# A change to a kernel

A Trainium2 kernel in Tile. Each change is traced through the code before it is run; then its result is given, and at the end why.

## The inputs

From the reference program:

~~~python
kernel_name = 'mk_xattn_ffn_d2_seqx_r4_0d2c97'
~~~

The reference program's inputs, by name, type and shape:

~~~text
x: float32 [4, 512, 256]
ctx_768: float32 [4, 1601, 192]
mask_BxS_bf1: bool [4, 512]
mask_BxS2_bf1: bool [4, 1601]
L0_xattn_Wq: float32 [256, 256]
L0_xattn_bq: float32 [256]
L0_xattn_Wk: float32 [192, 256]
L0_xattn_bk: float32 [256]
L0_xattn_Wv: float32 [192, 256]
L0_xattn_bv: float32 [256]
L0_xattn_Wo: float32 [256, 256]
L0_xattn_bo: float32 [256]
L0_ffn_Wg: float32 [256, 8]
L0_ffn_W11: float32 [8, 256, 512]
L0_ffn_W12: float32 [8, 256, 512]
L0_ffn_W2: float32 [8, 512, 256]
L1_xattn_Wq: float32 [256, 128]
L1_xattn_Wk: float32 [192, 128]
L1_xattn_Wv: float32 [192, 256]
L1_xattn_W_film_in: float32 [256, 512]
L1_xattn_b_film_in: float32 [512]
L1_xattn_W_film_out: float32 [256, 512]
L1_xattn_b_film_out: float32 [512]
L1_xattn_g_norm_in: float32 [256]
L1_xattn_b_norm_in: float32 [256]
L1_xattn_g_norm_out: float32 [256]
L1_xattn_b_norm_out: float32 [256]
L1_xattn_g_ffn: float32 [256]
L1_xattn_b_ffn: float32 [256]
L1_xattn_W1: float32 [256, 1024]
L1_xattn_b1: float32 [1024]
L1_xattn_W2: float32 [1024, 256]
L1_xattn_b2: float32 [256]
L1_xattn_log_dt: float32 [256]
L1_xattn_A_re: float32 [256, 64]
L1_xattn_A_im: float32 [256, 64]
L1_xattn_C_re: float32 [256, 64]
L1_xattn_C_im: float32 [256, 64]
L1_xattn_D_skip: float32 [256]
L1_xattn_mod_gate: float32 []
L1_ffn_Wq: float32 [16, 64, 256]
L1_ffn_Wk: float32 [16, 64, 256]
L1_ffn_Wv: float32 [8, 64, 256]
L1_ffn_Ws: float32 [16, 8, 256]
L1_ffn_Wd: float32 [16, 8, 256]
L1_ffn_Wo: float32 [8, 256, 64]
~~~

## The kernel

This version passes the check below. Parts that the changes do not touch are left out, as marked.

~~~python
import math
from contextlib import ExitStack
import numpy as np
import concourse.bass as bass
import concourse.tile as tile
from concourse import mybir
from concourse.masks import make_identity
from concourse._compat import with_exitstack
F32 = mybir.dt.float32
I32 = mybir.dt.int32
U8 = mybir.dt.uint8
AF = mybir.ActivationFunctionType
# ... lines 13 to 15 left out
P = 128
B, S, C = 4, 512, 256
NT = B * S // P
# ... lines 19 to 25 left out
AH, AD, AG = 16, 16, 4
CLAMP = 10000.0
FE, FI = 8, 512
XH, XD, TOPK = 4, 32, 32
# ... lines 30 to 33 left out
NS = 64
SH, SD, SE = 16, 64, 8
TWO_PI = 2.0 * math.pi
PI_IN = 3.1415925
MAGIC = 12582912.0
CW1 = 6.28125
CW2 = float(np.float32(round((TWO_PI - CW1) * 2**20) / 2**20))
CW3 = float(np.float32(TWO_PI - CW1 - CW2))
# ... lines 42 to 56 left out
    c0 = pool.tile([P, G], F32, name="c0", tag="c0")
    nc.sync.dma_start(c0, a["ctxT"][b, 0:P, :])
    c1 = pool.tile([CKV - P + 1, G], F32, name="c1", tag="c1")
# ... lines 60 to 62 left out
def attend(nc, tc, a, xr, ident, ones, evac, normalized, flag):
    NU = 26
    LEAD = 30
    with ExitStack() as st:
        wp = st.enter_context(tc.tile_pool(name="a_w", bufs=1))
        p1 = st.enter_context(tc.tile_pool(name="a_1", bufs=1))
        p2 = st.enter_context(tc.tile_pool(name="a_2", bufs=2))
        p3 = st.enter_context(tc.tile_pool(name="a_3", bufs=3))
# ... lines 71 to 160 left out
        def keys(b, e, n):
# ... lines 162 to 172 left out
            placed([kTs[gi % 4], kTs[gi % 4 + 1]], slice(o, o + wd), kc[:, :wd])
            yield
        def queries(b, e):
# ... lines 176 to 185 left out
            placed([qTs[gi % 4], qTs[gi % 4 + 1]], slice(0, S), qc)
# ... lines 187 to 191 left out
        def maxima_mm(gi, u, pair):
# ... lines 193 to 200 left out
            rows = {j: slice(32 * j, 32 * j + 32) for j in js}
# ... lines 202 to 240 left out
        def weights_mm(gi, c, pair, pT):
            wd = P if c < NG - 1 else GL
            for j in (2 * pair, 2 * pair + 1):
                rows = slice(32 * j, 32 * j + 32)
# ... lines 245 to 252 left out
                nc.scalar.activation(pT[:wd, j, :], pst[:wd, :], AF.Exp)
# ... lines 254 to 303 left out
        def output_rest(half):
            b, g = B - 1, AG - 1
            for i in range(2):
                q = slice((2 * half + i) * P, (2 * half + i + 1) * P)
# ... lines 308 to 314 left out
        def checked():
            m, low, one = [p3.tile([P, B * AG * 16], F32, name=n, tag="pT") for n in ("m", "low", "one")]
            nc.vector.tensor_reduce(m, mx.rearrange("p g q j n -> p (g q j) n"), AX.X, ALU.max)
            nc.vector.tensor_scalar(low, m, CLAMP, None, ALU.is_le)
            cnt = p1.tile([P, 2], F32, name="cnt")
            nc.vector.scalar_tensor_tensor(low, m, 104.0 - CLAMP, low, ALU.is_ge, ALU.mult, accum_out=cnt[:, 0:1])
            nc.vector.tensor_scalar(one, sums.rearrange("p g c -> p (g c)"), 0.5, None, ALU.is_ge)
# ... lines 322 to 330 left out
        for f in (queries_in(0), *heads_in(0, 0)):
            for _ in f:
                pass
        early[0] = False
        beside = (None for c in range(0, NG, 2) for _ in values(0, c))
        for s in range(0, LEAD, 2):
            x, y = s_unit(s), s_unit(s + 1)
            for _ in range(2):
                next(x), next(y)
            next(beside, None)
# ... lines 341 to 344 left out
        for _ in beside:
# ... lines 346 to 348 left out
        def step():
            while True:
# ... lines 351 to 354 left out
                if next(now[0], now) is None:
# ... lines 356 to 362 left out
        for t in range(n_steps + 40):
# ... lines 364 to 375 left out
            if gi < B * AG:
# ... lines 377 to 382 left out
                for _ in range(2):
                    if not lone[0] or pair == 0:
                        next(x), next(y, None)
# ... lines 386 to 391 left out
            if pair == 0 and t >= 4:
                g2, i2 = divmod(t - 4, NU)
                if g2 < B * AG:
                    gather(g2, i2 // 2, pTs.pop((g2, i2 // 2)))
                    if i2 // 2 == NG - 1:
# ... lines 397 to 400 left out
                        if g2 + 2 == B * AG:
                            at(t + 12, (None for qt in range(QT) for _ in output_most(qt)))
                        if g2 + 1 == B * AG:
                            at(t + 14, (None for half in range(2) for _ in output_rest(half)))
# ... lines 405 to 407 left out
            if pair == 1:
                step()
                if 1.8 * (len(todo) + len(due)) > (NU - i) / 2:
                    step()
            if gi >= B * AG:
                step()
        assert not todo and not late and not due and not now
def attend_any(nc, tc, a, xr, ident, ones, evac, normalized, to_channels):
    with ExitStack() as st:
        wp = st.enter_context(tc.tile_pool(name="g_w", bufs=1))
        p1 = st.enter_context(tc.tile_pool(name="g_1", bufs=1))
        p2 = st.enter_context(tc.tile_pool(name="g_2", bufs=2))
# ... lines 420 to 427 left out
        for j in range(4):
            nc.vector.tensor_copy(pick[:, j, :], ident[:, 32 * j + AD : 32 * j + AD + 1].to_broadcast([P, P]))
        spread = wp.tile([P, P], F32, name="spread")
        nc.vector.tensor_copy(
            spread.rearrange("p (j r) -> p j r", r=32),
            ident.rearrange("p (j r) -> p j r", r=32)[:, :, AD : AD + 1].to_broadcast([P, 4, 32]),
# ... lines 434 to 443 left out
        for b in range(B):
# ... lines 445 to 449 left out
            for c in range(NG):
                wd = P if c < NG - 1 else GL
                cols = slice(c * P, c * P + wd)
# ... lines 453 to 456 left out
            for g in range(AG):
                gi = b * AG + g
                cols = slice(g * P, (g + 1) * P)
# ... lines 460 to 471 left out
                for qt in range(QT):
                    for j in range(4):
                        rows = slice(32 * j, 32 * j + AD)
# ... lines 475 to 503 left out
                for c in range(NG):
                    wd = P if c < NG - 1 else GL
                    pT = p2.tile([P, 4, S], F32, name="pT", tag="pT")
                    for j in range(4):
                        rows = slice(32 * j, 32 * j + AD)
# ... lines 509 to 512 left out
                    nc.scalar.activation(pT[:wd], pT[:wd], AF.Exp)
                    for j in range(4):
                        vj = v[:wd, c, AG * g + j, :]
                        to = slice(32 * j, 32 * j + AD + 1)
                        nc.tensor.matmul(acc[to, :], vj, pT[:wd, j, :], start=(c == 0), stop=(c == NG - 1))
                for j in range(4):
                    to = slice(32 * j, 32 * j + AD + 1)
# ... lines 520 to 535 left out
        anynan = p1.tile([P, 1], I32, name="anynan")
        nc.vector.tensor_scalar(anynan, pn, 0.5, None, ALU.is_gt)
        for b in range(B):
            nc.vector.copy_predicated(
                oN[b], anynan.unsqueeze(2).to_broadcast([P, AG, S]), uni[:, b, :].unsqueeze(2).to_broadcast([P, AG, S])
# ... lines 541 to 548 left out
def second_any(nc, tc, a, xr, ctT, ident, normalized, to_channels):
    with ExitStack() as st:
        wp = st.enter_context(tc.tile_pool(name="h_w", bufs=1))
        p1 = st.enter_context(tc.tile_pool(name="h_1", bufs=1))
        p2 = st.enter_context(tc.tile_pool(name="h_2", bufs=2))
# ... lines 554 to 568 left out
        for b in range(B):
            c0 = p1.tile([P, G], F32, name="c0", tag="c0")
            nc.sync.dma_start(c0, a["ctxT"][b, 0:P, :])
            c1 = p1.tile([CKV - P, G], F32, name="c1", tag="c1")
            nc.sync.dma_start(c1, a["ctxT"][b, P:CKV, :])
            mrow = p1.tile([P, G], U8, name="mrow", tag="mrow")
# ... lines 575 to 594 left out
            for c in range(NG):
                w = P if c < NG - 1 else GL
                cols = slice(c * P, c * P + w)
# ... lines 598 to 601 left out
            for qt in range(QT):
                acc = p1.tile([P, G], F32, name="acc", tag="acc")
                for h in range(XH):
                    rows = slice(64 * (h % 2), 64 * (h % 2) + 64)
# ... lines 606 to 613 left out
                    top = p2.tile([P, TOPK], F32, name="top", tag="top")
                    left = p1.tile([P, G], F32, name="left", tag="left")
                    cur = sc
                    for r in range(TOPK // 8):
                        t8 = top[:, 8 * r : 8 * r + 8]
# ... lines 619 to 622 left out
                    nc.vector.tensor_scalar(nb, top[:, 0:1], -XSCALE, None, ALU.mult)
                    et = p2.tile([P, TOPK], F32, name="et", tag="et")
                    ssum = p2.tile([P, 1], F32, name="ssum", tag="ssum")
                    nc.scalar.activation(et, top, AF.Exp, bias=nb, scale=XSCALE, accum_out=ssum)
                    nc.scalar.activation(sc, sc, AF.Exp, bias=nb, scale=XSCALE)
# ... lines 628 to 651 left out
def kernel_body(ctx: ExitStack, tc: tile.TileContext, a: dict, out: bass.AP):
# ... lines 653 to 662 left out
    rev_i = const.tile([P, 8], I32, name="rev_i")
# ... lines 664 to 691 left out
    def normalize(dsts, srcs):
        mv, rs = ln_stats(srcs)
        for i, (d, s) in enumerate(zip(dsts, srcs)):
            nc.vector.tensor_scalar(d, s, mv[:, i, 0:1], rs[:, i : i + 1], ALU.subtract, ALU.mult)
    def normalized(srcs):
        got = [lnp.tile([P, C], F32, name="ln_x", tag="ln_x") for _ in srcs]
# ... lines 698 to 705 left out
    def top2_mask(pool, src, n, tag):
        def wide(v):
            return v.unsqueeze(2).to_broadcast([P, n, 8])
        rev_w = rev.unsqueeze(1).to_broadcast([P, n, 8])
        mask = pool.tile([P, n, 8], F32, name=f"{tag}_mask", tag=f"{tag}_mask")
        cur = src
        for k in range(2):
            top = pool.tile([P, n], F32, name=f"{tag}_top", tag=f"{tag}_top")
            nc.vector.tensor_reduce(top, cur, AX.X, ALU.max)
            t = pool.tile([P, n, 8], F32, name=f"{tag}_t", tag=f"{tag}_t")
            nc.vector.tensor_tensor(t, cur, wide(top), ALU.is_equal)
# ... lines 717 to 728 left out
    flag = const.tile([1, 1], I32, name="flag")
# ... lines 730 to 737 left out
    again = keep.tile([1, 1], I32, name="again")
    ctT = [keep.tile([P, 2, S], F32, name=f"ctT{b}", tag=f"ctT{b}") for b in range(B)]
    NBK = (2 * B * S + FE * (P - 1)) // P
    with ExitStack() as st:
        p1 = st.enter_context(tc.tile_pool(name="f_1", bufs=1))
        ps_1 = st.enter_context(tc.tile_pool(name="f_p1", bufs=1, space=PSUM))
        ps_2 = st.enter_context(tc.tile_pool(name="f_p2", bufs=2, space=PSUM))
        st.enter_context(tc.manual_schedule(engines={mybir.EngineType.PE, mybir.EngineType.DVE, mybir.EngineType.Activation}))
        tt, ts, stt = nc.vector.tensor_tensor, nc.vector.tensor_scalar, nc.vector.scalar_tensor_tensor
        def run(*gs):
            for g in gs:
                for _ in g:
                    pass
        turn, holding, held = [0], [], []
# ... lines 752 to 769 left out
        wg = p1.tile([P, 2, FE], F32, name="wg")
# ... lines 771 to 786 left out
            c0 = p1.tile([P, G], F32, name="c0", tag="c0")
            nc.sync.dma_start(c0, a["ctxT"][b, 0:P, :])
            c1 = p1.tile([CKV - P, G], F32, name="c1", tag="c1")
            nc.sync.dma_start(c1, a["ctxT"][b, P:CKV, :])
            mrow = p1.tile([P, G], U8, name="mrow", tag="mrow")
# ... lines 792 to 795 left out
        def queries2(b):
# ... lines 797 to 799 left out
            ts(neg, mv[:, :, 0], -1.0, None, ALU.mult)
            xl = [lnp.tile([P, C], F32, name="ln_x", tag="ln_x") for _ in srcs]
            for i, (d, x) in enumerate(zip(xl, srcs)):
                nc.scalar.activation(d, x, AF.Identity, bias=neg[:, i : i + 1])
                nc.scalar.activation(d, d, AF.Copy, scale=rs[:, i : i + 1])
# ... lines 805 to 817 left out
        def keys2(b, c):
            c0, c1, mrow = cs[b]
            kT = kTs[b, c] = (p_x if b % 2 else p1).tile([P, GQ], F32, name=f"xkT{c}", tag=f"xkT{c}")
            nc.gpsimd.memset(kT[:, G:], 0.0)
            for o, w in NKV:
                pk = bank([P, 512], "pk")
                nc.tensor.matmul(pk[:, :w], wk0[:, c, :], c0[:, o : o + w], start=True, stop=False)
                nc.tensor.matmul(pk[:, :w], wk1[:, c, :], c1[:, o : o + w], start=False, stop=True)
                def out(o=o, w=w, pk=pk):
                    nc.scalar.copy(kT[:, o : o + w], pk[:, :w])
                    if o + w == G:
                        for r in (XD, 64 + XD):
                            nc.gpsimd.tensor_scalar(
                                kT[r : r + 1, :G], mrow[r : r + 1, :], -1.0, BIG, ALU.add, ALU.mult
                            )
                            nc.gpsimd.memset(kT[r : r + 1, G:], -BIG)
                then(out)
                yield
        def values2(b):
            c0, c1, _ = cs[b]
            v = vs[b] = p_x.tile([P, NG, C], F32, name="xv", tag="xv", bufs=2)
            for c in range(0, NG, 2):
                pv = bank([P, 2, C], "pv")
                for i in range(min(2, NG - c)):
                    w = P if c + i < NG - 1 else GL
                    cols = slice((c + i) * P, (c + i) * P + w)
# ... lines 844 to 850 left out
        scs, ones4, others4, es, tops, th = {}, {}, {}, {}, {}, {}
        dgs, rss, masked = {}, {}, [None]
        H4 = GQ // 4
        def scores2(k):
            b, qt, c = k // 16, k // 4 % 4, k // 2 % 2
            sc = [p_x.tile([P, GQ], F32, name="sc", tag="sc", bufs=6) for _ in range(2)]
            for h in range(2):
                scs[k + h] = sc[h]
            for o in range(0, GQ, 512):
                w = min(512, GQ - o)
                pss = [ps_2.tile([P, 512], F32, name="pss", tag="pss") for _ in range(2)]
                for h in range(2):
                    rows = slice(64 * h, 64 * h + 64)
# ... lines 864 to 885 left out
        def largest(k):
            b, j = divmod(k, 16)
            if j == 0:
                tops[b] = p_x.tile([P, 16, 48], F32, name="tops", tag="tops", bufs=2)
                th[b] = p_x.tile([P, 16], F32, name="th", tag="th", bufs=2)
            top, t32 = tops[b][:, j, :], th[b][:, j : j + 1]
# ... lines 892 to 895 left out
            for i in range(4):
                t8 = top[:, 8 + 8 * i : 16 + 8 * i]
                nc.vector.max(t8, m)
                if i == 0:
                    nc.scalar.activation(nb, top[:, 8:9], AF.Copy, scale=-XSCALE)
                    nc.scalar.activation(e, sc[:, :G], AF.Exp, bias=nb, scale=XSCALE)
# ... lines 902 to 905 left out
            nc.vector.max(top[:, 0:8], r)
            yield
            tt(top[:, 40:48], top[:, 38:30:-1], top[:, 0:8], ALU.min)
            nc.vector.tensor_reduce(t32, top[:, 39:48], AX.X, ALU.max)
            if k + 1 < 16 * B:
                yield from fours(k + 1)
            stt(e, sc[:, :G], t32, e, ALU.is_ge, ALU.mult, accum_out=ssum)
# ... lines 913 to 915 left out
        def counted(k):
            b, j = divmod(k, 16)
            if k % 4 == 0:
                masked[0] = p_x.tile([P, P], F32, name="tmi", tag="tmi")
                nc.scalar.activation(masked[0], ident, AF.Copy, scale=tm4[:, k // 4 : k // 4 + 1])
            dg = dgs[k] = p_x.tile([P, P], F32, name="dg", tag="dg", bufs=2)
            nc.scalar.activation(dg, masked[0], AF.Copy, scale=rss.pop(k))
            sc = scs.pop(k)
            nc.scalar.activation(sc, sc, AF.Sign, bias=th[b][:, j : j + 1], scale=-1.0, accum_out=below[:, k : k + 1])
        def checked(b):
            gt = p_x.tile([P, 16, 40], F32, name="gt", tag="hi")
            tt(gt, tops[b][:, :, 0:40], th[b].unsqueeze(2).to_broadcast([P, 16, 40]), ALU.is_gt)
# ... lines 928 to 962 left out
                yield
        load_ctx2(0)
        ex = ExitStack()
        p_b = ex.enter_context(tc.tile_pool(name="f_b", bufs=2))
        p_s = ex.enter_context(tc.tile_pool(name="f_s", bufs=1))
        ps_b = ex.enter_context(tc.tile_pool(name="f_pb", bufs=1, space=PSUM))
# ... lines 969 to 975 stand in the diff
        row_i = p_s.tile([P, 1], I32, name="row_i")
        nc.gpsimd.iota(row_i, pattern=[[0, 1]], base=0, channel_multiplier=1)
        row = p_s.tile([P, 1], F32, name="row")
        before = p_s.tile([P, P], F32, name="before")
        token = p_s.tile([P, NT], F32, name="token")
        u = da = ph = quarter = angle0 = fmax = fmin = None
        def s4_setup():
            nonlocal u, da, ph, quarter, angle0, fmax, fmin
# ... lines 984 to 991 stand in the diff
                nc.sync.dma_start(t[0:NS], src)
                nc.sync.dma_start(t[NS:P], src)
# ... lines 994 to 1092 stand in the diff
            ts(fmin, quarter, -0.4999997, None, ALU.add)
        ws, kcs = {}, {}
        def s4_products(m, half):
            pk = ps_2.tile([P, 4, P], F32, name="pk", tag="pss")
            for s in range(4):
                q, t = 2 * half + s // 2, s % 2
                ch = 32 * m + 8 * q
# ... lines 1100 to 1104 left out
            kc = kcs[m, half] = p_s.tile([P, 4, P], F32, name="kc", tag="kc", bufs=3)
# ... lines 1106 to 1110 left out
            flat = tk.rearrange("p s c -> p (s c)")
            for s in range(4):
                o, x = s * P + 16 * (s % 2), 0 if s < 3 else 32
                diagonal = flat[:, o - x : o - x + 144].rearrange("p (j x) -> p j x", x=36)[:, :, x : x + 4]
                ch = 32 * m + 16 * half + 4 * s
                nc.scalar.copy(kT4[:, :, ch : ch + 4], diagonal.rearrange("p j n -> p n j"))
        def s4_powers():
            vs_, wide_, his = {}, {}, {}
            def scaled(i):
                if i < C // 8:
                    v = vs_[i] = p_s.tile([P, 8, P], F32, name="v", tag="s4", bufs=NSB)
                    for d in range(8):
                        nc.scalar.activation(v[:, d, :], step, AF.Copy, scale=ph[:, 8 * i + d : 8 * i + d + 1])
            def magnitudes(i):
                some_da = da[:, 8 * i : 8 * i + 64].unsqueeze(2)
                for n, w, of in (("e_hi", 8, step[:, 0:P:16]), ("e_lo", 16, step[:, 0:16])):
                    e = p_s.tile([P, 64, w], F32, name=n, tag=n, bufs=2)
                    his[i // 8, n] = e
                    tt(e, some_da.to_broadcast([P, 64, w]), of.unsqueeze(1).to_broadcast([P, 64, w]), ALU.mult)
                    yield
                    nc.scalar.activation(e, e, AF.Exp)
            def times(i, n):
                w, ch = wide_[i], slice(8 * (i % 8), 8 * (i % 8) + 8)
                e = his[i // 8, n]
                if n == "e_hi":
                    e = e[:, ch, :].rearrange("p d h -> p (d h)").unsqueeze(2).to_broadcast([P, 64, 16])
                    w = w.rearrange("p d (h l) -> p (d h) l", l=16)
                else:
                    e = e[:, ch, :].unsqueeze(2).to_broadcast([P, 8, 8, 16])
# ... lines 1140 to 1143 left out
            for i in range(C // 8 + 1):
                if i < C // 8:
                    v = vs_.pop(i)
                    w = wide_[i] = p_s.tile([P, 8, P], F32, name="w", tag="s4", bufs=NSB)
                    ts(w, v, quarter, MAGIC, ALU.add, ALU.add)
                    yield
                    scaled(i + 1)
                    stt(w, w, MAGIC, v, ALU.subtract, ALU.subtract)
                    yield
                    ts(w, w, fmax, fmin, ALU.min, ALU.max)
                    yield
                    nc.scalar.activation(w, w, AF.Sin, scale=-TWO_PI, bias=angle0)
# ... lines 1156 to 1168 left out
                        s4_turned(m - 1, 0)
                    if q == 1:
                        s4_products(m - 1, 1)
                    if q == 2:
                        s4_turned(m - 1, 1)
            yield
            s4_products(m - 1, 1)
# ... lines 1176 to 1181 stand in the diff
            xn = xns[b] = p_s.tile([P, QT, C], F32, name="xn", tag="s4", bufs=NSB)
            mv, rs = mvs.pop(b)
            for i in range(QT):
                ts(xn[:, i, :], xr[b * QT + i], mv[:, i, 0:1], rs[:, i : i + 1], ALU.subtract, ALU.mult)
            nc.sync.dma_start(xs[b * S : (b + 1) * S, :].rearrange("(i p) c -> p i c", p=P), xn)
        def gated(b):
            for i in range(QT):
# ... lines 1189 to 1192 left out
        for b in range(B + 2):
            if b < B:
                mvs[b] = ln_stats([xr[b * QT + i] for i in range(QT)])
            if 0 < b <= B:
                normal(b - 1)
                xnTs[b - 1] = p_s.tile([P, 2, S], F32, name="xnT", tag="s4", bufs=NSB)
                run(channels(xnTs[b - 1], [xns[b - 1][:, i, :] for i in range(QT)]))
            if b > 1:
                gated(b - 2)
        nc.vector.tensor_copy(step, step_i)
        nc.vector.tensor_copy(row, row_i)
        ts(before, step, row, None, ALU.is_gt)
        ts(token, step[:, 0:NT], float(P), row, ALU.mult, ALU.add)
        ts(tm4, tmask, 1.0 / XH, None, ALU.mult)
        sm = p_s.tile([P, NT, FE], F32, name="sm")
# ... lines 1208 to 1219 stand in the diff
        ms, w2s, on = [], [], []
        cur = sm
        for c in range(2):
            top = p_s.tile([P, NT], F32, name=f"top{c}")
            nc.vector.tensor_reduce(top, cur, AX.X, ALU.max)
            t8 = p_s.tile([P, NT, FE], F32, name="t8", tag="t8")
            tt(t8, cur, wide(top), ALU.is_equal)
            tt(t8, t8, rev.unsqueeze(1).to_broadcast([P, NT, FE]), ALU.mult)
            first = p_s.tile([P, NT], F32, name="first", tag="first")
            nc.vector.tensor_reduce(first, t8, AX.X, ALU.max)
            m = p_s.tile([P, NT, FE], F32, name=f"m{c}")
            tt(m, t8, wide(first), ALU.is_equal)
            stt(m, t8, 0.0, m, ALU.is_gt, ALU.mult)
            if c == 0:
                rest = p_s.tile([P, NT, FE], F32, name="rest")
                stt(rest, m, TAKEN, sm, ALU.mult, ALU.add)
                cur = rest
            ms.append(m)
        both = p_s.tile([P, NT, FE], F32, name="both")
        tt(both, ms[0], ms[1], ALU.add)
        pc = ps_1.tile([P, 2, NT, FE], F32, name="pc", tag="mm0")
# ... lines 1241 to 1247 stand in the diff
        tt(place, pc[:, 0, :, :], s0, ALU.subtract)
        d = 1
        while d < NT:
            nc.vector.tensor_copy(s1[:, 0:d, :], s0[:, 0:d, :])
            tt(s1[:, d:, :], s0[:, d:, :], s0[:, : NT - d, :], ALU.add)
            s0, s1 = s1, s0
            d *= 2
        tt(place, place, s0, ALU.add)
        def blocks_of(dst, n):
            ts(dst, n, 1.0 / P, -0.498, ALU.mult, ALU.add)
            ts(dst, dst, MAGIC, MAGIC, ALU.add, ALU.subtract)
        nb = p_s.tile([P, FE], F32, name="nb_e")
        ts(nb, s0[:, NT - 1, :], float(P - 1), None, ALU.add)
        blocks_of(nb, nb)
        e0, e1 = [p_s.tile([P, FE], F32, name=n) for n in ("e0", "e1")]
        nc.vector.tensor_copy(e0, nb)
        d = 1
        while d < FE:
            nc.vector.tensor_copy(e1[:, 0:d], e0[:, 0:d])
            tt(e1[:, d:], e0[:, d:], e0[:, : FE - d], ALU.add)
            e0, e1 = e1, e0
            d *= 2
# ... lines 1270 to 1283 stand in the diff
            slot = p_s.tile([P, NT], F32, name=f"slot{c}")
            blk = p_s.tile([P, NT], F32, name=f"blk{c}")
            tt(t8, ms[c], place, ALU.mult)
            nc.vector.tensor_reduce(slot, t8, AX.X, ALU.add)
            at = p1.tile([P, NT], I32, name=f"y_at{c}")
            nc.vector.tensor_copy(at, slot)
            y_at.append(at)
            blocks_of(blk, slot)
            stt(slot, blk, -float(P), slot, ALU.mult, ALU.add)
            here = p_s.tile([P, NT], F32, name=f"here{c}")
            nc.vector.tensor_reduce(here, ms[c], AX.X, ALU.add)
            tt(here, here, token, ALU.mult)
            ids = p_s.tile([P, NT, NBK], F32, name="ids", tag="ids", bufs=2)
            tt(ids, step[:, 0:NBK].unsqueeze(1).to_broadcast([P, NT, NBK]), blk.unsqueeze(2).to_broadcast([P, NT, NBK]), ALU.is_equal)
            tt(ids, ids, here.unsqueeze(2).to_broadcast([P, NT, NBK]), ALU.mult)
            for h in range(2):
                rows = p_s.tile([P, 8, P], F32, name="rows", tag="s4", bufs=NSB)
                tt(
                    rows, step.unsqueeze(1).to_broadcast([P, 8, P]),
                    slot[:, 8 * h : 8 * h + 8].unsqueeze(2).to_broadcast([P, 8, P]), ALU.is_equal,
                )
                for i in range(8):
# ... lines 1306 to 1311 stand in the diff
        for c in range(2):
            w_c = p1.tile([P, NT], F32, name=f"w_c{c}")
            tt(t8, ms[c], sm, ALU.mult)
            nc.vector.tensor_reduce(w_c, t8, AX.X, ALU.add)
            ws2.append(w_c)
        tt(gm, ws2[0], ws2[1], ALU.add)
        ts(gm, gm, 1e-8, None, ALU.add)
# ... lines 1319 to 1327 left out
        def fetch(i):
            if i >= NBK:
# ... lines 1330 to 1333 left out
        def weights(i, n):
            if i < NBK:
                wbs[i, n] = p_b.tile([P, 4 * C], F32, name=f"wb{n}", tag=f"wb{n}", bufs=2)
                by_index(wbs[i, n], a[f"f_w{n}"], w_at[:, i : i + 1])
# ... lines 1338 to 1368 left out
        def kernel_steps():
            yield from setup
            yield from s4_powers()
        powers = kernel_steps()
        def some(n):
            for _ in range(n):
                next(powers, None)
        turned(0)
        for i in range(NBK + 1):
            if i + 1 < NBK:
                turned(i + 1)
            if i < NBK:
# ... lines 1381 to 1387 left out
            if i < NBK:
                inner(i, 1)
                weights(i + 2, 1)
            some(3)
        run(powers)
        def result(t, c):
            yg = p1.tile([P, C], F32, name="yg", tag="yg", bufs=5)
            by_index(yg, ys, y_at[c][:, t : t + 1])
# ... lines 1396 to 1401 stand in the diff
        holding.append(True)
        for c in range(2):
            got = [(t, c, result(t, c)) for t in range(QT)]
            for g in got:
                add(*g)
        stats[0] = ln_stats(xr[:QT])
# ... lines 1408 to 1415 left out
        for g in (queries2(0), scores2(0)):
            late_step()
            for _ in g:
                release()
        pair = scores2(2)
        for n in range(2):
            next(pair)
            release()
            if n == 0:
                run(fours(0))
# ... lines 1426 to 1429 left out
        for k in range(K + 8):
# ... lines 1431 to 1437 left out
            if b + 1 < B:
                if j == 4:
                    load_ctx2(b + 1)
                if j == 6:
                    ahead = (None for g in [*(keys2(b + 1, c) for c in range(2)), values2(b + 1)] for _ in g)
# ... lines 1443 to 1449 left out
            for n, g in enumerate(todo):
# ... lines 1451 to 1453 left out
                if n > 0:
                    next(vector, None)
                next(g, None)
            run(vector)
# ... lines 1458 to 1464 left out
        ts(below, below, float(GQ - TOPK), None, ALU.not_equal)
# ... lines 1466 to 1468 left out
        ts(again, pw, 0.5, None, ALU.is_gt)
# ... lines 1470 to 1472 left out
    with ExitStack() as st:
        wp = st.enter_context(tc.tile_pool(name="y_w", bufs=1))
        p1 = st.enter_context(tc.tile_pool(name="y_1", bufs=1))
        p2 = st.enter_context(tc.tile_pool(name="y_2", bufs=2))
# ... lines 1477 to 1479 left out
        tt, stt = nc.vector.tensor_tensor, nc.vector.scalar_tensor_tensor
# ... lines 1481 to 1487 left out
        nc.sync.dma_start(gate, a["x_gate"].to_broadcast([P, 1]))
        row = {}
        for name in ("gi", "bi", "go", "bo", "dskip", "b2"):
            row[name] = wp.tile([P, C], F32, name=f"row_{name}", tag=f"row_{name}")
            nc.sync.dma_start(row[name], a[f"x_{name}"].to_broadcast([P, C]))
# ... lines 1493 to 1505 left out
        for n, key in enumerate(("x_bfi", "x_bfo")):
            r = wp.tile([P, 2, C], F32, name=f"fb{n}")
            nc.sync.dma_start(r, a[key].rearrange("o (h c) -> o h c", h=2).to_broadcast([P, 2, C]))
# ... lines 1509 to 1526 left out
        def over(r):
            return r.unsqueeze(1).to_broadcast([P, QT, C])
        films, xls, xins = {}, {}, {}
        def film(b, n):
# ... lines 1531 to 1534 left out
            for qt in range(QT):
# ... lines 1536 to 1538 left out
                stt(fs[:, qt, :], pf[:, 0:C], gate, fb[n][:, 0, :], ALU.mult, ALU.add)
                stt(fh[:, qt, :], pf[:, C:], gate, fb[n][:, 1, :], ALU.mult, ALU.add)
        def by_row(dsts, srcs):
# ... lines 1542 to 1545 left out
            for i, (d, x) in enumerate(zip(dsts, srcs)):
                nc.scalar.activation(d, x, AF.Identity, bias=neg[:, i : i + 1])
                nc.scalar.activation(d, d, AF.Copy, scale=rs[:, i : i + 1])
                yield
        def run(*gs):
            for g in gs:
                for _ in g:
                    pass
        def prepared(b):
# ... lines 1555 to 1561 left out
            tt(xin, xin, over(row["gi"]), ALU.mult)
            nc.gpsimd.tensor_tensor(xin, xin, over(row["bi"]), ALU.add)
# ... lines 1564 to 1567 left out
        run(prepared(0))
        film(0, 1)
        for b in range(B):
            xin = xins.pop(b)
            yf = p1.tile([P, 8, C], F32, name="yf", tag="yf")
            for f in range(4):
# ... lines 1574 to 1583 left out
                tt(m2, px, kbb[:, f, :].unsqueeze(1).to_broadcast([P, 2, C]), ALU.mult)
                nc.gpsimd.tensor_tensor(yf[:, f, :], m1[:, 0, :], m2[:, 1, :], ALU.subtract)
                nc.gpsimd.tensor_tensor(yf[:, 4 + f, :], m2[:, 0, :], m1[:, 1, :], ALU.add)
            xt = p1.tile([P, QT, C], F32, name="xt", tag="xt")
            nc.gpsimd.tensor_tensor(xin, xin, over(row["dskip"]), ALU.mult)
            film(b + 1, 0)
            for qt in range(QT):
                py = ps_a.tile([P, C], F32, name="py", tag="pa")
# ... lines 1592 to 1598 left out
            hn = [lnp.tile([P, C], F32, name="ln_x", tag="ln_x") for _ in range(QT)]
            run(by_row(hn, [xt[:, i, :] for i in range(QT)]))
# ... lines 1601 to 1609 left out
            nc.gpsimd.tensor_tensor(xt, xt, over(row["b2"]), ALU.add)
            ahead = prepared(b + 1)
            h1 = p1.tile([P, HID // P, S], F32, name="h1", tag="h1")
            for m in range(HID // P):
# ... lines 1614 to 1617 left out
                next(ahead, None)
                next(ahead, None)
            run(ahead)
# ... lines 1621 to 1626 left out
            run(by_row([yo[:, i, :] for i in range(QT)], [xt[:, i, :] for i in range(QT)]))
            nc.gpsimd.tensor_tensor(yo, yo, over(row["go"]), ALU.mult)
            nc.gpsimd.tensor_tensor(yo, yo, over(row["bo"]), ALU.add)
# ... lines 1630 to 1632 left out
    with ExitStack() as st:
        wp = st.enter_context(tc.tile_pool(name="d_w", bufs=1))
        p1 = st.enter_context(tc.tile_pool(name="d_1", bufs=1))
        p2 = st.enter_context(tc.tile_pool(name="d_2", bufs=2))
        p3 = st.enter_context(tc.tile_pool(name="d_3", bufs=3))
# ... lines 1638 to 1641 left out
        tt = nc.vector.tensor_tensor
# ... lines 1643 to 1653 left out
        after = []
        def inputs(b):
# ... lines 1656 to 1659 left out
            xn = [lnp.tile([P, C], F32, name="ln_x", tag="ln_x") for _ in range(QT)]
            for i, x in enumerate(xn):
                nc.scalar.activation(x, xr[b * QT + i], AF.Identity, bias=neg[:, i : i + 1])
                nc.scalar.activation(x, x, AF.Copy, scale=rs[:, i : i + 1])
# ... lines 1664 to 1671 left out
        def top2(mask, src):
            n = QT * SH
            def wide(v):
                return v.unsqueeze(2).to_broadcast([P, n, 8])
            rev_w = rev.unsqueeze(1).to_broadcast([P, n, 8])
            cur = src
            for k in range(2):
                top = p1.tile([P, n], F32, name="dt_top", tag="dt_top")
                nc.vector.tensor_reduce(top, cur, AX.X, ALU.max)
                yield 0.7
                t = p1.tile([P, n, 8], F32, name="dt_t", tag="dt_t")
                tt(t, cur, wide(top), ALU.is_equal)
# ... lines 1684 to 1711 left out
        def gates(b):
# ... lines 1713 to 1718 left out
            for _ in range(3):
                yield next(late)
# ... lines 1721 to 1724 left out
        def mixed(b, qt):
# ... lines 1726 to 1733 left out
            for e in range(SE):
                m_w = mixes[b][:, qt * SH : (qt + 1) * SH, e].unsqueeze(2).to_broadcast([P, SH, SD])
                p_w = pp[:, e, :].unsqueeze(1).to_broadcast([P, SH, SD])
# ... lines 1737 to 1744 left out
        def pair_in(u):
            b, m = divmod(u, NH)
            cols = slice(m * P, (m + 1) * P)
# ... lines 1748 to 1782 left out
        def scores(u, it):
# ... lines 1784 to 1787 left out
            pss = [ps_s.tile([P, S], F32, name="pss", tag="pss") for _ in range(2)]
            for j in range(2):
                rows = slice(64 * j, 64 * j + SD)
                nc.tensor.matmul(pss[j], qT[rows, it * P : (it + 1) * P], kT[rows, :], start=True, stop=True)
            for j in range(2):
# ... lines 1793 to 1795 left out
                nc.scalar.activation(pe, pss[j], AF.Exp, bias=nm, accum_out=sums[u][:, it, j : j + 1])
# ... lines 1797 to 1814 left out
        def by_expert(u):
# ... lines 1816 to 1825 left out
            nc.vector.tensor_tensor(
                mw, mos[b].rearrange("p (q h) e -> p q h e", q=QT)[:, :, 2 * m : 2 * m + 2, :],
                rs.unsqueeze(3).to_broadcast([P, QT, 2, SE]), ALU.mult,
# ... lines 1829 to 1831 left out
            for it in range(QT):
                a_w = ao[:, it, :, :].unsqueeze(2).to_broadcast([P, 2, SE, SD])
                m_w = mw[:, it, :, :].unsqueeze(3).to_broadcast([P, 2, SE, SD])
# ... lines 1835 to 1845 left out
        def run(g):
            for _ in g:
                pass
        def upto(g, us):
            while us > 0:
                n = next(g, None)
# ... lines 1852 to 1861 left out
        run(inputs(0))
        run(pair_in(0))
        run(gates_in(0))
# ... lines 1865 to 1871 left out
        run(fill)
        run(mixed(0, 0))
        run(pair_in(1))
# ... lines 1875 to 1879 left out
        for u in range(NP + 1):
            b, m = divmod(u, NH)
            for c in range(QT):
                if u + 1 < NP:
                    scores(u + 1, c)
                if c == 1 and u > 0:
                    experts = by_expert(u - 1)
                    next(experts)
                if c > 0:
                    next(experts, None)
                if u == 0 and c < QT - 1:
                    run(values0[c])
# ... lines 1892 to 1895 left out
                if (m, c) == (NH - 1, QT - 1):
                    run(fill)
                if c == 0 and u + 2 < NP:
                    ins[u] = pair_in(u + 2)
                if c % 2 == 0 and u in ins:
                    next(ins[u])
                if (m, c) == (0, 3) and b > 0:
                    outs = (None for it in range(QT) for _ in outputs(b - 1, it))
                next(outs, None)
# ... lines 1905 to 1914 left out
        for _ in outs:
# ... lines 1916 to 1930 left out
def _arrays(i):
# ... lines 1932 to 1936 left out
    def experts(n):
        w = i[f"L0_ffn_{n}"]
        return w.reshape(FE, -1, P, w.shape[2]).transpose(0, 2, 1, 3).reshape(FE * P, 4 * C)
    d = {
# ... lines 1941 to 1975 left out
        "s_dt": i["L1_xattn_log_dt"][None],
# ... lines 1977 to 2003 left out
~~~

## The check

Each version is built for the chip and then run in the instruction-level simulator with its race detector on. The run must end, and the outputs must be finite and agree with the reference within bounds. A version can fail by a data race, a semaphore race, a deadlock, NaN or inf, wrong values, a read of memory that it has not written, or a refusal by the build. The simulator fills memory that was never written with NaN and refuses most reads of bytes that still belong to an earlier tile. Tile gives a tile its slot at its first write; tiles of one tag take their slots in the order in which the code first writes them, while other ready work may be reordered; a deadlock over slots is found when the kernel is built.

## Change 1, to the kernel above

~~~diff
--- before.py
+++ after.py
@@ -969,7 +969,7 @@
         dram = st.enter_context(tc.tile_pool(name="f_d", bufs=1, space=bass.MemoryType.DRAM))
         xs = dram.tile([B * S, C], F32, name="xs")
         ys = dram.tile([NBK * P, C], F32, name="ys")
-        NSB = 10
+        NSB = 7
         step_i = p_s.tile([P, P], I32, name="step_i")
         nc.gpsimd.iota(step_i, pattern=[[1, P]], base=0, channel_multiplier=0)
         step = p_s.tile([P, P], F32, name="step")
@@ -984,8 +984,8 @@
             parts = []
             def s4_tile(name):
                 if not parts:
-                    big = p_s.tile([P, 4, C], F32, name="s4", tag="s4", bufs=NSB)
-                    parts.extend(big[:, i, :] for i in range(4))
+                    big = p_s.tile([P, 8, C], F32, name="s4k", tag="s4k", bufs=3)
+                    parts.extend(big[:, i, :] for i in range(8))
                 return parts.pop()
             def twice(name, src):
                 t = s4_tile(name)
@@ -994,99 +994,107 @@
                 return t
             da, ph = [p_s.tile([P, C], F32, name=n, tag=n) for n in ("da", "ph")]
             u = p_s.tile([P, C, 4], F32, name="u")
+            dt = s4_tile("dt")
+            nc.sync.dma_start(dt, a["s_dt"].to_broadcast([P, C]))
             ar, ai = twice("ar", a["s_ar"]), twice("ai", a["s_ai"])
             cr, ci = twice("cr", a["s_cr"]), twice("ci", a["s_ci"])
-            dt = s4_tile("dt")
-            nc.sync.dma_start(dt, a["s_dt"].to_broadcast([P, C]))
+            quarter = p_s.tile([P, 1], F32, name="quarter")
+            nc.gpsimd.memset(quarter[0:NS], 0.25)
+            nc.gpsimd.memset(quarter[NS:P], 0.0)
+            yield
             nc.scalar.activation(dt, dt, AF.Exp)
             db = s4_tile("db")
             tt(da, dt, ar, ALU.mult)
             tt(db, dt, ai, ALU.mult)
-            k0, r0 = s4_tile("k0"), s4_tile("r0")
+            k0 = s4_tile("k0")
             ts(k0, db, 1.0 / TWO_PI, MAGIC, ALU.mult, ALU.add)
-            yield
             ts(k0, k0, MAGIC, None, ALU.subtract)
-            stt(r0, k0, -CW1, db, ALU.mult, ALU.add)
-            stt(r0, k0, -CW2, r0, ALU.mult, ALU.add)
-            yield
-            stt(r0, k0, -CW3, r0, ALU.mult, ALU.add)
-            ts(ph, r0, 1.0 / TWO_PI, None, ALU.mult)
-            ts(r0, r0, -PI_IN, PI_IN, ALU.max, ALU.min)
-            yield
-            sb, hs = s4_tile("sb"), s4_tile("hs")
-            nc.scalar.activation(sb, r0, AF.Sin)
-            nc.scalar.activation(hs, r0, AF.Sin, scale=0.5)
-            th, em = s4_tile("th"), s4_tile("em")
+            stt(db, k0, -CW1, db, ALU.mult, ALU.add)
+            stt(db, k0, -CW2, db, ALU.mult, ALU.add)
+            stt(db, k0, -CW3, db, ALU.mult, ALU.add)
+            ts(ph, db, 1.0 / TWO_PI, None, ALU.mult)
+            ts(db, db, -PI_IN, PI_IN, ALU.max, ALU.min)
+            p128 = s4_tile("p128")
+            ts(p128, ph, 128.0, MAGIC, ALU.mult, ALU.add)
+            ts(p128, p128, MAGIC, None, ALU.subtract)
+            stt(p128, ph, 128.0, p128, ALU.mult, ALU.subtract)
+            f8, z8 = [p_s.tile([P, 2, 4, C], F32, name=n, tag="s4k", bufs=3) for n in ("f8", "z8")]
+            for i in range(2):
+                for n in range(4):
+                    ts(f8[:, i, n, :], p128, float(n), 0.25 - 0.25 * i, ALU.mult, ALU.add)
+            ts(z8, f8, MAGIC, None, ALU.add)
+            stt(z8, z8, MAGIC, f8, ALU.subtract, ALU.subtract)
+            ts(z8, z8, 0.4999999, -0.4999999, ALU.min, ALU.max)
+            yield
+            hs, th, em = k0, p128, s4_tile("em")
+            nc.scalar.activation(hs, db, AF.Sin, scale=0.5)
+            nc.scalar.activation(db, db, AF.Sin)
+            nc.scalar.activation(z8, z8, AF.Sin, scale=-TWO_PI)
+            sb = db
             nc.scalar.activation(th, da, AF.Tanh, scale=0.5)
             nc.scalar.activation(em, da, AF.Exp)
+            for n in range(4):
+                nc.scalar.activation(f8[:, 0, n, :], da, AF.Exp, scale=float(P * n))
+            yield
             stt(em, em, 1.0, th, ALU.add, ALU.mult)
             tt(hs, hs, hs, ALU.mult)
-            er, ei = s4_tile("er"), s4_tile("ei")
+            er = th
             ts(er, hs, -2.0, 1.0, ALU.mult, ALU.add)
-            yield
             tt(er, er, em, ALU.mult)
+            yield
             stt(er, hs, -2.0, er, ALU.mult, ALU.add)
+            ei = hs
             stt(ei, em, 1.0, sb, ALU.add, ALU.mult)
-            yield
-            den, t0 = s4_tile("den"), s4_tile("t0")
+            den, t0 = em, dt
             tt(den, ar, ar, ALU.mult)
             tt(t0, ai, ai, ALU.mult)
+            yield
             tt(den, den, t0, ALU.add)
-            yield
             nc.vector.reciprocal(den, den)
-            qr, qi = s4_tile("qr"), s4_tile("qi")
+            yield
+            qr, qi = sb, f8[:, 1, 0, :]
             tt(qr, er, ar, ALU.mult)
             tt(t0, ei, ai, ALU.mult)
-            yield
             tt(qr, qr, t0, ALU.add)
             tt(qr, qr, den, ALU.mult)
+            yield
             tt(qi, ei, ar, ALU.mult)
-            yield
             tt(t0, er, ai, ALU.mult)
             tt(qi, qi, t0, ALU.subtract)
             tt(qi, qi, den, ALU.mult)
             yield
-            dr, di = s4_tile("dr"), s4_tile("di")
+            dr, di = er, ei
             tt(dr, cr, qr, ALU.mult)
             tt(t0, ci, qi, ALU.mult)
             tt(dr, dr, t0, ALU.subtract)
-            yield
             ts(dr, dr, 2.0, None, ALU.mult)
+            yield
             tt(di, cr, qi, ALU.mult)
             tt(t0, ci, qr, ALU.mult)
-            yield
             tt(di, di, t0, ALU.add)
             ts(di, di, 2.0, None, ALU.mult)
-            p128 = s4_tile("p128")
-            ts(p128, ph, 128.0, MAGIC, ALU.mult, ALU.add)
-            yield
-            ts(p128, p128, MAGIC, None, ALU.subtract)
-            stt(p128, ph, 128.0, p128, ALU.mult, ALU.subtract)
-            zr, zi, f0 = s4_tile("zr"), s4_tile("zi"), s4_tile("f0")
-            for n in range(4):
-                for z, quarter in ((zr, 0.25), (zi, 0.0)):
-                    ts(f0, p128, float(n), quarter, ALU.mult, ALU.add)
-                    ts(z, f0, MAGIC, None, ALU.add)
-                    stt(z, z, MAGIC, f0, ALU.subtract, ALU.subtract)
-                    ts(z, z, 0.4999999, -0.4999999, ALU.min, ALU.max)
-                    nc.scalar.activation(z, z, AF.Sin, scale=-TWO_PI)
-                nc.scalar.activation(f0, da, AF.Exp, scale=float(P * n))
-                tt(zr, zr, f0, ALU.mult)
-                tt(zi, zi, f0, ALU.mult)
-                top, low = slice(0, NS), slice(NS, P)
-                tt(f0[top], di[top], zi[top], ALU.mult)
-                tt(t0[top], dr[top], zr[top], ALU.mult)
-                tt(u[top, :, n], t0[top], f0[top], ALU.subtract)
-                tt(f0[low], di[low], zr[low], ALU.mult)
-                tt(t0[low], dr[low], zi[low], ALU.mult)
-                stt(u[low, :, n], t0[low], -1.0, f0[low], ALU.mult, ALU.subtract)
+            yield
+            tt(z8[:, 0], z8[:, 0], f8[:, 0], ALU.mult)
+            yield
+            tt(z8[:, 1], z8[:, 1], f8[:, 0], ALU.mult)
+            yield
+            t4, s4 = f8[:, 0], f8[:, 1]
+            u_n = u.rearrange("p c n -> p n c")
+            for part, w, v in ((slice(0, NS), z8[:, 0], z8[:, 1]), (slice(NS, P), z8[:, 1], z8[:, 0])):
+                n = part.stop - part.start
+                dr4 = dr[part].unsqueeze(1).to_broadcast([n, 4, C])
+                di4 = di[part].unsqueeze(1).to_broadcast([n, 4, C])
+                tt(t4[part], dr4, w[part], ALU.mult)
                 yield
-            quarter = p_s.tile([P, 1], F32, name="quarter")
-            nc.gpsimd.memset(quarter[0:NS], 0.25)
-            nc.gpsimd.memset(quarter[NS:P], 0.0)
+                tt(s4[part], di4, v[part], ALU.mult)
+                yield
+                if part.start == 0:
+                    tt(u_n[part], t4[part], s4[part], ALU.subtract)
+                else:
+                    stt(u_n[part], t4[part], -1.0, s4[part], ALU.mult, ALU.subtract)
+                yield
             angle0 = p_s.tile([P, 1], F32, name="angle0")
             ts(angle0, quarter, TWO_PI, None, ALU.mult)
-            yield
             fmax = p_s.tile([P, 1], F32, name="fmax")
             ts(fmax, quarter, 0.4999997, None, ALU.add)
             fmin = p_s.tile([P, 1], F32, name="fmin")
@@ -1176,6 +1184,7 @@
             yield
             s4_turned(m - 1, 1)
         setup = s4_setup()
+        next(setup)
         pg = ps_b.tile([P, NT, FE], F32, name="pg", tag="po", bufs=1)
         xns, xnTs, mvs = {}, {}, {}
         def normal(b):
@@ -1208,12 +1217,14 @@
         gm = p_s.tile([P, NT], F32, name="gm")
         def wide(v):
             return v.unsqueeze(2).to_broadcast([P, NT, FE])
+        next(setup)
         nc.vector.tensor_copy(sm, pg)
         nc.vector.tensor_reduce(gm, sm, AX.X, ALU.max)
         tt(sm, sm, wide(gm), ALU.subtract)
         nc.scalar.activation(sm, sm, AF.Exp)
         first_keys = keys2(0, 0)
         next(first_keys)
+        next(setup)
         nc.vector.tensor_reduce(gm, sm, AX.X, ALU.add)
         nc.vector.reciprocal(gm, gm)
         tt(sm, sm, wide(gm), ALU.mult)
@@ -1241,7 +1252,7 @@
         flat = both.rearrange("p t e -> p (t e)")
         nc.tensor.matmul(pc[:, 0, :, :].rearrange("p t e -> p (t e)"), before, flat, start=True, stop=True)
         nc.tensor.matmul(pc[:, 1, :, :].rearrange("p t e -> p (t e)"), ones, flat, start=True, stop=True)
-        run(first_keys, keys2(0, 1))
+        run(first_keys)
         s0, s1 = [p_s.tile([P, NT, FE], F32, name=n) for n in ("s0", "s1")]
         nc.vector.tensor_copy(s0, pc[:, 1, :, :])
         place = p_s.tile([P, NT, FE], F32, name="place")
@@ -1270,14 +1281,6 @@
         tt(e1, e0, nb, ALU.subtract)
         ts(e1, e1, float(P), None, ALU.mult)
         tt(place, place, e1.unsqueeze(1).to_broadcast([P, NT, FE]), ALU.add)
-        be = p_s.tile([P, NBK], F32, name="be")
-        ts(be, step[:, 0:NBK], e0[:, 0:1], None, ALU.is_ge)
-        for e in range(1, FE):
-            stt(be, step[:, 0:NBK], e0[:, e : e + 1], be, ALU.is_ge, ALU.add)
-        ts(be, be, float(FE - 1), float(P), ALU.min, ALU.mult)
-        ts(be, be, row, None, ALU.add)
-        w_at = p_s.tile([P, NBK], I32, name="w_at")
-        nc.vector.tensor_copy(w_at, be)
         pt = ps_b.tile([P, NBK], F32, name="pt", tag="po", bufs=1)
         y_at = []
         for c in range(2):
@@ -1306,6 +1309,17 @@
                     nc.tensor.matmul(
                         pt, rows[:, i, :], ids[:, 8 * h + i, :], start=(c == 0 and h == 0 and i == 0), stop=(c == 1 and h == 1 and i == 7)
                     )
+            if c == 0:
+                be = p_s.tile([P, NBK], F32, name="be")
+                ts(be, step[:, 0:NBK], e0[:, 0:1], None, ALU.is_ge)
+                for e in range(1, FE):
+                    stt(be, step[:, 0:NBK], e0[:, e : e + 1], be, ALU.is_ge, ALU.add)
+                ts(be, be, float(FE - 1), float(P), ALU.min, ALU.mult)
+                ts(be, be, row, None, ALU.add)
+                w_at = p_s.tile([P, NBK], I32, name="w_at")
+                nc.vector.tensor_copy(w_at, be)
+        for _ in range(7):
+            next(setup)
         x_at = p_s.tile([P, NBK], I32, name="x_at")
         nc.vector.tensor_copy(x_at, pt)
         ws2 = []
@@ -1396,6 +1410,7 @@
             return yg
         def add(t, c, yg):
             stt(xr[t], yg, ws2[c][:, t : t + 1], xr[t], ALU.mult, ALU.add)
+        run(keys2(0, 1))
         ex.close()
         p_x = st.enter_context(tc.tile_pool(name="f_x", bufs=1, reuse_waits="tile"))
         ps_x = st.enter_context(tc.tile_pool(name="f_px", bufs=1, space=PSUM, reuse_waits="tile"))
~~~

### Trace

1. The hunks in order.
   - `NSB` goes from 10 to 7: the slots of tag "s4" in `p_s`.
   - `s4_tile` now cuts `[P, 8, C]` tiles of a new tag "s4k", `bufs=3`, into 8 parts.
   - The body of `s4_setup` is rewritten: buffers are reused by alias, `f8` and `z8` are also tag "s4k", `quarter` is written first, and the per-`n` loop becomes wide operations on `[P, 4, C]`.
   - `next(setup)` is added once after `s4_setup()`, once before the `sm` copy and once after `next(first_keys)`.
   - `run(first_keys, keys2(0, 1))` becomes `run(first_keys)`, and `run(keys2(0, 1))` moves to just before `ex.close()`.
   - `be`/`w_at` move into the `c == 0` trip of the slot loop, and seven `next(setup)` calls follow that loop.

2. Tag "s4" with 7 slots. The printed users are `xn`, `xnT`, `rows`, `v`, `w` and formerly the setup tiles. In the gating loop, trip b allocates `xns[b-1]` and `xnTs[b-1]`, and `gated(b-2)` runs after them, so about two pairs are live, 4 tiles of 7. Later, `scaled(i + 1)` keeps one `v` ahead. Part of the `s4_powers` body is left out, so its exact peak cannot be formed; nothing printed exceeds 7.

3. Size of the tags. A `[P, 4, C]` or `[P, 8, P]` F32 tile is 4096 bytes per partition. Before: 10 × 4096 = 40960 bytes. After: 7 × 4096 + 3 × 8192 = 28672 + 24576 = 53248 bytes. Growth is 12288 bytes. The other pools are partly left out, so the total cannot be formed and no refusal can be shown.

4. Parts handed out by `s4_tile`. The first call finds `parts` empty, makes the first "s4k" tile (call it K1) and fills 8 parts. `twice` calls `s4_tile` once and loads both halves with two DMAs. In code order:
   - `dt`: 1
   - `ar`, `ai`: 2, 3
   - `cr`, `ci`: 4, 5
   - `db`: 6
   - `k0`: 7
   - `p128`: 8

   After `p128` the list is empty and K1 is full.

5. The other tiles of the tag. `f8, z8 = [p_s.tile([P, 2, 4, C], F32, name=n, tag="s4k", bufs=3) for n in ("f8", "z8")]` makes K2 and K3. `ts(f8[:, i, n, :], p128, ...)` first writes K2 and `ts(z8, f8, MAGIC, ...)` first writes K3. All three slots are now held.

6. Next segment: `hs, th, em = k0, p128, s4_tile("em")`. `hs` and `th` are aliases, but `em` is a ninth call. `if not parts` is true, so a fourth "s4k" tile, K4, is made. Its first write is `nc.scalar.activation(em, da, AF.Exp)`. Question: is any of K1, K2, K3 finished by then?

7. K1 after that write: `tt(den, ar, ar, ALU.mult)`, `tt(t0, ai, ai, ALU.mult)` with `t0 = dt`, `tt(dr, cr, qr, ALU.mult)` and `tt(di, cr, qi, ALU.mult)` all touch K1. The final ones are the reads of `dr4` and `di4`, because `dr, di = er, ei` are `th` and `hs`, parts of K1. K2 is read by `tt(z8[:, 0], z8[:, 0], f8[:, 0], ALU.mult)` and reused as `t4, s4`. K3 is read as `w` and `v` in the last loop. So all three have accesses after K4's first write.

8. Could those accesses run first, so that a slot comes free? K1's last uses read `dr`, which needs `er`. `tt(er, er, em, ALU.mult)` reads `em`, and `stt(ei, em, 1.0, sb, ALU.add, ALU.mult)` does as well. The last uses of K3 are the products with `dr4` and `di4`, and those of K2 are the reads of `t4` and `s4` that write `u_n`; both depend on `em` in the same way. In addition, DVE and Activation are under `tc.manual_schedule`, and each of these uses stands later in the code than the write of `em`. So K4 waits for the release of K1, K2 or K3, and each release waits for an instruction that needs `em`. The cycle closes on data alone, on every schedule.

9. Could the count be off by one? `den, t0 = em, dt`, `qr, qi = sb, f8[:, 1, 0, :]` and `sb = db` take no part. `p128` is a real call and precedes `em`. The parts count is `range(8)`. Eight calls precede `em`, so the ninth is certain. The old body could open further tiles since its tag had 10 slots; the new tag has 3 and needs 4.

10. Aliasing within the setup. `hs` (= `k0`) is written by `Sin` of `db` before `nc.scalar.activation(db, db, AF.Sin)` overwrites it. `th` (= `p128`) is written after the `f8` loop has read it. `ei = hs` is overwritten only after `stt(er, hs, -2.0, er, ...)` has read it. `qi` sits in `f8[:, 1, 0]`; its last reads, in `dr`/`di`, precede the write of `s4 = f8[:, 1]`. Tile derives these dependences from the accesses. The values hold.

11. The two-input operations on `part` use slices that start at 0 or 64 for both inputs and the output, so both SBUF inputs start in the same quadrant. The Trainium skill's hang condition for VectorE needs different start quadrants, so it is not met. This closes.

12. Generator trips. The three early `next(setup)` calls run the loads, the range reduction, then the activations that include `em`. Seven more reach the yield after the first `z8` product, and `kernel_steps` drains the rest before `s4_powers`. The yields suffice, so `StopIteration` does not arise. `quarter` is written before the first yield and `fmax` reads it at the end.

13. `w_at` is built from `e0`, `step` and `row`, all written before the slot loop, and still ahead of `weights`, whose calls come later. The DVE operations sit between matmuls of the `pt` group but touch no PSUM. `keys2(0, 1)` writes its `kT` in `p1` for b = 0, before `queries2(0), scores2(0)` run. Its `bank` helper is left out, so nothing further is claimed.

14. Weighing. The slot cycle on "s4k" is certain: the fourth tile, through `em`, is needed before any of the three held tiles can be released. The 12 KiB growth could be refused earlier, but the printed lines do not show that. Tile finds a deadlock over slots when the kernel is built, so the expected failure is a deadlock reported there.

Verdict before the run: it deadlocks (chance of passing: 3 in 100).

### Result

The version deadlocked.

~~~text
DeadlockException: Deadlock detected!
Tile xkT0_26957 (needed by I-26958, InstMemset from kernel.py::821) is waiting for a slot of tag 'xkT0' (without tag= or offset=, a tile's tag is its name) of pool 'f_1' (bufs=1); all of that tag's slots are held by xkT0_21933.
Tile xkT1_27117 (needed by I-27118, InstMemset from kernel.py::821) is waiting for a slot of tag 'xkT1' (without tag= or offset=, a tile's tag is its name) of pool 'f_1' (bufs=1); all of that tag's slots are held by xkT1_25096.
Tile c0_25634 (needed by I-25635, InstDMACopy from kernel.py::788) is waiting for a slot of tag 'c0' (without tag= or offset=, a tile's tag is its name) of pool 'f_1' (bufs=1); all of that tag's slots are held by c0_21687.
Tile c1_25636 (needed by I-25637, InstDMACopy from kernel.py::790) is waiting for a slot of tag 'c1' (without tag= or offset=, a tile's tag is its name) of pool 'f_1' (bufs=1); all of that tag's slots are held by c1_21689.
Tile mrow_25638 (needed by I-25639, InstDMACopy from kernel.py::793) is waiting for a slot of tag 'mrow' (without tag= or offset=, a tile's tag is its name) of pool 'f_1' (bufs=1); all of that tag's slots are held by mrow_21691.
Tile s4k_21939 (needed by I-21944, InstActivation from kernel.py::1035) is waiting for a slot of tag 's4k' (without tag= or offset=, a tile's tag is its name) of pool 'f_s' (bufs=3); all of that tag's slots are held by f8_21916, s4k_21718, z8_21917.
Tile pk_21987 (needed by I-21988, InstMatmult from kernel.py::824) is waiting for a slot of tag 'mm0' of pool 'f_p1' (bufs=1); all of that tag's slots are held by pk_21979.
Tile wb0_22205 (needed by I-22208, InstDMACopy from kernel.py::1337) is waiting for a slot of tag 'wb0' (without tag= or offset=, a tile's tag is its name) of pool 'f_b' (bufs=2); all of that tag's slots are held by wb0_22152, wb0_22168.
[cut]
~~~

## Trying a fix

Steps 4 to 8 hold: s4k_21939 is the tile opened for em, and s4k_21718, f8_21916 and z8_21917 hold the bufs=3 slots. em needs storage already held; f8[:, 1, 1, :] is idle until s4 overwrites it, after den's last read. The message is cut.

~~~diff
--- before.py
+++ after.py
@@ -1027,5 +1027,5 @@
             ts(z8, z8, 0.4999999, -0.4999999, ALU.min, ALU.max)
             yield
-            hs, th, em = k0, p128, s4_tile("em")
+            hs, th, em = k0, p128, f8[:, 1, 1, :]
             nc.scalar.activation(hs, db, AF.Sin, scale=0.5)
             nc.scalar.activation(db, db, AF.Sin)
~~~

Exactly eight s4_tile calls remain, so tag s4k has three tiles for three slots and needs no more space. z8 has finished reading f8[:, 1] before em is written, qi uses the separate index 0, and den is last read before s4. The remaining risk is a second deadlock hidden so far, from NSB = 7 or from the later keys2(0, 1), since bank and parts of s4_powers are left out. The rest of the aliasing counts out. Chance of passing: 86 in 100.

The patched version passed the check.

The run confirms that three "s4k" tiles fit the three slots and that neither `NSB = 7` nor the later `keys2(0, 1)` deadlocks in this version, which was not run on a chip. It does not prove any hunk alone. The patch cures the fault and gives up no part of the change: the Exp into `em` already stood behind the Sin of `z8`. Another place is both `bufs=3`, raised to 4 for 8192 more bytes per partition; that was not run, and the printed lines do not show whether it fits.

## Why change 1 failed

The rule, from the check's text and the message: a tile gets its slot at its first write and, when all of its tag's slots are held, waits until a holder is released, so a tile that then feeds the last uses of every holder can never get one. Before the change each setup tile held four parts and tag "s4" had ten slots, so a further part request could open another tile. The other listed waits are likely work stuck behind this one; the message draws no link.

On a chip. The build stops while the instructions are being ordered, so no program exists and nothing reaches a chip.

The trace in hindsight. The trace's forecast was right. Steps 4 to 8 decided it, and they hold.

Step 12 is false in "Seven more reach the yield after the first `z8` product". The printed yields put the tenth `next(setup)` at the yield after `ts(di, di, 2.0, None, ALU.mult)`; the first `z8` product comes one resumption later.

Step 3 (growth 12288 bytes) left space open. The patched version, with the same slot counts and sizes for both tags, passed, so the growth fits. Steps 2 and 13 rested partly on left-out lines; the pass bears out seven slots for "s4" and the later `keys2(0, 1)` in the patched version.

To carry over. When separate scratch tiles become parts of a few large tiles under a small `bufs`, count every part request up to the first possible release, and check whether the last uses of all the current holders wait for the first write of the one more tile that is opened, by data or by a fixed order of instructions.
